# Edge loading split over two DMA queues, and row scaling in the sort phase shared between ScalarE and VectorE

A Trainium2 kernel in raw Bass, reviewed for correctness before it was run.

## The reference

~~~python
import numpy as np
import jax
import jax.numpy as jnp
def _softmax(x, axis=-1):
    return jax.nn.softmax(x, axis=axis)
def _gelu(x):
    return jax.nn.gelu(x, approximate=True)
def _silu(x):
    return jax.nn.silu(x)
def _sigmoid(x):
    return jax.nn.sigmoid(x)
def _layernorm(x, axis=-1, eps=1e-05):
    m = jnp.mean(x, axis=axis, keepdims=True)
    v = jnp.var(x, axis=axis, keepdims=True)
    return (x - m) / jnp.sqrt(v + eps)
def _scatter_add(tgt, idx, src, axis=0):
    return tgt.at[idx].add(src)
def _segment_sum(src, seg, n):
    return jax.ops.segment_sum(src, seg, n)
kernel_name = 'mk_gnn_resnorm_d1_gnn_r32_2a2f4e'
def setup_inputs(seed: int=0):
    np.random.seed(seed)
    _w = jnp.asarray
    def _rec_inputs():
        import jax
        import jax.numpy as jnp
        _gk = jax.random.key(seed)
        x = -0.000202 + 1 * jax.random.normal(jax.random.fold_in(_gk, 1), (50000, 64), jnp.float32)
        _s = jax.random.randint(jax.random.fold_in(_gk, 2), (25000,), 0, 50000, jnp.int32)
        _d = jax.random.randint(jax.random.fold_in(_gk, 3), (25000,), 0, 50000, jnp.int32)
        _loop = jnp.arange(50000, dtype=jnp.int32)
        src = jnp.concatenate([_s, _d, _loop])
        dst = jnp.concatenate([_d, _s, _loop])
        _o = jnp.argsort(dst, stable=True)
        src = src[_o]
        dst = dst[_o]
        return (x, src, dst)
    x, src, dst = _rec_inputs()
    def _L0_gnn_setup():
        import jax, jax.numpy as jnp
        import numpy as np
        N_NODES = 3125
        N_EDGES = 50000
        D = 64
        def _ngcf_conv(x, W1, W2, src, dst, n_nodes):
            ones = jnp.ones(src.shape[0], dtype=x.dtype)
            deg_out = jnp.clip(jax.ops.segment_sum(ones, src, num_segments=n_nodes), 1.0)
            deg_in = jnp.clip(jax.ops.segment_sum(ones, dst, num_segments=n_nodes), 1.0)
            norm = jax.lax.rsqrt(deg_out[src] * deg_in[dst])
            h_src = x[src]
            h_dst = x[dst]
            msg = (h_src @ W1 + h_src * h_dst @ W2) * norm[:, None]
            agg = jax.ops.segment_sum(msg, dst, num_segments=n_nodes)
            return x @ W1 + agg
        key = jax.random.key(seed)
        ks = jax.random.split(key, 8)
        s = 1.0 / np.sqrt(D)
        return {'x': jax.random.normal(ks[0], (N_NODES, D), dtype=jnp.float32), 'edge_src': jax.random.randint(ks[1], (N_EDGES,), 0, N_NODES, dtype=jnp.int32), 'edge_dst': jax.random.randint(ks[2], (N_EDGES,), 0, N_NODES, dtype=jnp.int32), 'W1_1': jax.random.normal(ks[3], (D, D), dtype=jnp.float32) * s, 'W2_1': jax.random.normal(ks[4], (D, D), dtype=jnp.float32) * s, 'W1_2': jax.random.normal(ks[5], (D, D), dtype=jnp.float32) * s, 'W2_2': jax.random.normal(ks[6], (D, D), dtype=jnp.float32) * s}
    _L0_gnn_all = _L0_gnn_setup()
    _L0_gnn_in = {k: v for k, v in _L0_gnn_all.items() if k in ('W1_1', 'W2_1', 'W1_2', 'W2_2')}
    del _L0_gnn_all
    return {'x': x, 'src': src, 'dst': dst, 'L0_gnn_W1_1': _L0_gnn_in['W1_1'], 'L0_gnn_W2_1': _L0_gnn_in['W2_1'], 'L0_gnn_W1_2': _L0_gnn_in['W1_2'], 'L0_gnn_W2_2': _L0_gnn_in['W2_2']}
def reference(x, src, dst, L0_gnn_W1_1, L0_gnn_W2_1, L0_gnn_W1_2, L0_gnn_W2_2):
    import jax
    import jax.numpy as jnp
    def _L0_gnn_ref(x, edge_src, edge_dst, W1_1, W2_1, W1_2, W2_2):
        import jax, jax.numpy as jnp
        import numpy as np
        N_NODES = 3125
        N_EDGES = 50000
        D = 64
        def _ngcf_conv(x, W1, W2, src, dst, n_nodes):
            ones = jnp.ones(src.shape[0], dtype=x.dtype)
            deg_out = jnp.clip(jax.ops.segment_sum(ones, src, num_segments=n_nodes), 1.0)
            deg_in = jnp.clip(jax.ops.segment_sum(ones, dst, num_segments=n_nodes), 1.0)
            norm = jax.lax.rsqrt(deg_out[src] * deg_in[dst])
            h_src = x[src]
            h_dst = x[dst]
            msg = (h_src @ W1 + h_src * h_dst @ W2) * norm[:, None]
            agg = jax.ops.segment_sum(msg, dst, num_segments=n_nodes)
            return x @ W1 + agg
        n = x.shape[0]
        h = _ngcf_conv(x, W1_1, W2_1, edge_src, edge_dst, n)
        h = jax.nn.relu(h)
        h = _ngcf_conv(h, W1_2, W2_2, edge_src, edge_dst, n)
        return h
    x = _layernorm(x + _L0_gnn_ref(x, src, dst, L0_gnn_W1_1, L0_gnn_W2_1, L0_gnn_W1_2, L0_gnn_W2_2), axis=-1)
    return x
_drawn_inputs = setup_inputs
def setup_inputs(seed=0):
    import zlib
    import numpy as np
    out = dict(_drawn_inputs(seed))
    spreads = {}
    factors = {}
    for name, (base, spread) in spreads.items():
        noise = np.random.default_rng([zlib.crc32(name.encode()), seed]).standard_normal(out[name].shape)
        drawn = base * np.exp(spread * noise) if base else spread * noise
        out[name] = jnp.asarray(drawn.astype(out[name].dtype))
    for name, factor in factors.items():
        out[name] = (out[name] * factor).astype(out[name].dtype)
    return out
~~~

## The kernel before

This version passed the check below.

Parts that the change does not touch are left out, as marked.

~~~python
from contextlib import ExitStack
import numpy as np
import concourse.bass as bass
from concourse import mybir
P = 128
N_NODES, D, N_EDGES = 50000, 64, 100000
EPS = 1e-5
F32 = mybir.dt.float32
I32 = mybir.dt.int32
ALU = mybir.AluOpType
ACT = mybir.ActivationFunctionType
AX = mybir.AxisListType
P = 128
GN = 8
GROUP_NODES = GN * P
GROUPS = -(-N_NODES // GROUP_NODES)
TILES = GROUPS * GN
FULL_TILES = N_NODES // P
LAST_ROWS = N_NODES - FULL_TILES * P
CG = GN + 1
CHUNKS = GROUPS * CG
GROUP_SLOTS = CG * P
EB = 7
RUN = EB * P
EP = -(-N_EDGES // RUN)
LAST_RUN = N_EDGES - (EP - 1) * RUN
RAWS = EP * EB
RG = RAWS // GROUPS
HALO = P
WIN = 9
BACK = 4
SPAN = RG // 2 - 1 + WIN
GRID = (GROUPS - 1) * CG + SPAN
NO_EDGE = 65536
FAR = 10000.0
CAP = 2000.0
REACH = [[t for t in (j - 1, j, j + 1) if 0 <= t < GN] for j in range(CG)]
WIDTH = [P * len(r) for r in REACH]
SKIP = [P * (r[0] - (j - 1)) for j, r in enumerate(REACH)]
START = [sum(WIDTH[:j]) for j in range(CG)]
F16 = mybir.dt.float16
BF16 = mybir.dt.bfloat16
assert GROUPS % 2 == 1 and RAWS == GROUPS * RG and RG % 2 == 0 and LAST_RUN > HALO and TILES - FULL_TILES == 2
def runs(e, first, last):
    return e[first * RUN:last * RUN].rearrange("(p j) -> p j", j=RUN)
def place_edges(nc, src, dst, keepers):
    k = keepers
    with ExitStack() as ctx:
        def sb(name, shape, dt=F32):
            return ctx.enter_context(nc.sbuf_tensor("a_" + name, shape, dt))
        def sem(name):
            return ctx.enter_context(nc.semaphore("a_" + name))
        W = HALO + RUN
# ... lines 54 to 59 left out
            sb(n, [EP, RUN]) for n in ("kept_before", "starts", "base", "behind", "slot", "keep", "dev", "degree", "m1", "m2", "col_s", "col_n"))
        place_i, target_i, lane_i, col_i, high_i, low_i = (sb(n, [EP, RUN], I32) for n in ("place_i", "target_i", "lane_i", "col_i", "high_i", "low_i"))
        lane, high, low = (sb(n, [EP, RUN]) for n in ("lane", "high", "low"))
        base_row, carry_row, carry = sb("base_row", [1, EP]), sb("carry_row", [1, EP + 1]), sb("carry", [EP, 1])
        win_s, win_n = sb("win_s", [P, RAWS]), sb("win_n", [P, RAWS])
        bank = [ctx.enter_context(nc.psum_tensor(f"a_bank{i}", [P, 512], F32)) for i in range(8)]
        padded, edges_in, w_in, consts, selected = sem("padded"), sem("edges_in"), sem("w_in"), sem("consts"), sem("selected")
        made, ints_made, floats_made = sem("made"), sem("ints_made"), sem("floats_made")
        base_made, base_up, carry_made, carry_down = sem("base_made"), sem("base_up"), sem("carry_made"), sem("carry_down")
        bytes_made, degree_made, columns_made, dev_made = (sem(n) for n in ("bytes_made", "degree_made", "columns_made", "dev_made"))
        turned, copied = sem("turned"), sem("copied")
        block = ctx.enter_context(nc.Block())
        OWN = slice(HALO, W)
        BEFORE = slice(HALO - 1, W - 1)
        by_raw = lambda a: a.rearrange("q (p b) -> q b p", b=EB)
        ARRAYS = [(high, k.parts[:, :, 0], bytes_made, 1), (low, k.parts[:, :, 1], bytes_made, 1), (degree, k.deg_r[:, :], degree_made, 1),
                  (lane, k.lane_r[:, :], floats_made, 2), (col_s, k.rel_c[:, :, 0], columns_made, 1), (col_n, k.rel_c[:, :, 1], columns_made, 2),
                  (dev, k.parts[:, :, 2], dev_made, 1)]
        BY_DVE = {4: win_s, 5: win_n}
        def halves(a):
            return [(bank[(2 * a + h) % 8], 4 * h, min(4, EB - 4 * h)) for h in range(2)]
        @block.sync
        def _(sp):
            for l in range(2):
                for j in range(2):
                    sp.dma_start(k.wcat[j * D:(j + 1) * D, l, :], k.weights[2 * l + j]).then_inc(w_in, 16)
            sp.wait_ge(padded, 1)
            for e, to in ((dst, d_i), (src, s_i)):
                sp.dma_start(to[0:EP - 1, OWN], runs(e, 0, EP - 1)).then_inc(edges_in, 16)
                sp.dma_start(to[EP - 1:EP, HALO:HALO + LAST_RUN], e[(EP - 1) * RUN:N_EDGES].unsqueeze(0)).then_inc(edges_in, 16)
                sp.dma_start(to[1:EP, 0:HALO], runs(e, 0, EP - 1)[:, RUN - HALO:RUN]).then_inc(edges_in, 16)
            sp.dma_start(d_i[0:EP - 2, W:W + 1], runs(dst, 1, EP - 1)[:, 0:1], allow_slow_non_contiguous=True).then_inc(edges_in, 16)
            sp.dma_start(d_i[EP - 2:EP - 1, W:W + 1], dst[(EP - 1) * RUN:(EP - 1) * RUN + 1].unsqueeze(0)).then_inc(edges_in, 16)
            sp.wait_ge(w_in, 64)
        @block.gpsimd
        def _(pool):
            G = nc.gpsimd
            free = dict(allow_small_or_imprecise_dtypes=True)
            G.memset(k.ident[:, :], 0.0).then_inc(selected, 1)
            G.iota(number[:, :], pattern=[[1, W]], base=1 - HALO, channel_multiplier=RUN, **free).then_inc(consts, 1)
            pool.wait_ge(selected, 1)
            G.affine_select(out=k.ident[:, :], in_=k.ident[:, :], compare_op=ALU.not_equal, fill=1.0,
                            base=0, pattern=[[-1, P]], channel_multiplier=1).then_inc(consts, 1)
            G.iota(win_s[:, :], pattern=[[CG, GROUPS], [1, RG // 2], [0, 2]], base=-BACK, channel_multiplier=0, **free).then_inc(consts, 1)
            G.iota(win_n[:, :], pattern=[[1, RAWS // 2], [0, 2]], base=-BACK, channel_multiplier=0, **free).then_inc(consts, 1)
            G.iota(k.place[:, :], pattern=[[1, 3 * P]], base=0, channel_multiplier=0, **free).then_inc(consts, 1)
            G.iota(k.place16[:, :], pattern=[[1, TILES]], base=0, channel_multiplier=0, **free).then_inc(consts, 1)
            G.iota(k.lane_no[:, :], pattern=[[1, 1]], base=0, channel_multiplier=1, **free).then_inc(consts, 1)
            G.iota(k.lanes[:, :, :], pattern=[[1, P], [0, RG]], base=0, channel_multiplier=0, **free)
        @block.tensor
        def _(pe):
            pe.wait_ge(consts, 7)
            for a, (array, _, ready, value) in enumerate(ARRAYS):
                if a == 3:
                    pe.wait_ge(base_made, 1)
                    nc.tensor.transpose(bank[6][0:1, 0:EP], base[:, RUN - 1:RUN], k.ident[0:EP, 0:EP]).then_inc(base_up, 1)
                    pe.wait_ge(carry_made, 1)
                    nc.tensor.matmul(bank[7][0:EP, 0:1], carry_row[0:1, 0:EP], k.ones[0:1, 0:1], start=True, stop=True).then_inc(carry_down, 1)
                pe.wait_ge(ready, value)
                if a >= 4:
                    pe.wait_ge(copied, a - 3)
                for b0, first, n in halves(a):
                    for b in range(n):
                        last = nc.tensor.transpose(b0[:, b * EP:(b + 1) * EP], array[:, (first + b) * P:(first + b + 1) * P],
                                                   k.ident[0:EP, 0:EP])
                last.then_inc(turned, 1)
        @block.scalar
        def _(act):
            act.wait_ge(edges_in, 128)
            nc.scalar.activation(sf[:, :], s_i[:, :], ACT.Copy).then_inc(floats_made, 1)
            act.wait_ge(ints_made, 1)
            nc.scalar.activation(high[:, :], high_i[:, :], ACT.Copy)
            nc.scalar.activation(low[:, :], low_i[:, :], ACT.Copy).then_inc(bytes_made, 1)
            for a, (_, to, _, _) in enumerate(ARRAYS):
                if a == 3:
# ... lines 135 to 143 left out
        def _(dve):
            V = nc.vector
            n = [0]
            def step(ins):
                n[0] += 1
                ins.then_inc(made, 1)
                dve.wait_ge(made, n[0])
            V.memset(s_i[:, :], 0)
            V.memset(d_i[:, :], NO_EDGE).then_inc(padded, 1)
            V.memset(k.eps[:, :], EPS)
            V.memset(k.ones[:, :], 1.0)
            V.memset(k.tally[:, :], 0.0)
            V.memset(k.extreme[:, :], 0.0)
            V.memset(carry_row[:, :], 0.0)
            dve.wait_ge(consts, 7)
            dve.wait_ge(edges_in, 128)
            step(V.tensor_copy(df[:, :], d_i[:, :]))
            V.tensor_single_scalar(high_i[:, :], s_i[:, OWN], 8, op=ALU.logical_shift_right)
            V.tensor_single_scalar(low_i[:, :], s_i[:, OWN], 255, op=ALU.bitwise_and).then_inc(ints_made, 1)
            V.tensor_single_scalar(place_i[:, :], d_i[:, OWN], GROUP_NODES - 1, op=ALU.bitwise_and)
            step(V.tensor_single_scalar(group_i[:, :], d_i[:, HALO - 1:W], GROUP_NODES.bit_length() - 1, op=ALU.logical_shift_right))
            step(V.tensor_copy(group[:, :], group_i[:, :]))
            dve.wait_ge(floats_made, 1)
            V.tensor_tensor(step_up[:, :], df[:, 1:W + 1], df[:, 0:W], ALU.subtract)
            step(V.tensor_tensor(is_self[:, :], sf[:, :], df[:, 0:W], ALU.is_equal))
            step(V.scalar_tensor_tensor(drop[:, :], step_up[:, :], 0.0, is_self[:, :], ALU.not_equal, ALU.mult))
            step(V.tensor_tensor(drop_no[:, :], drop[:, :], number[:, :], ALU.mult))
            step(V.tensor_tensor_scan(last_drop[:, :], drop_no[:, :], drop_no[:, :], 0.0, ALU.max, ALU.max))
            step(V.tensor_tensor(m1[:, :], number[:, OWN], last_drop[:, BEFORE], ALU.subtract))
            step(V.tensor_tensor(degree[:, :], m1[:, :], drop[:, OWN], ALU.mult))
            V.tensor_scalar(degree[:, :], degree[:, :], CAP, None, ALU.min).then_inc(degree_made, 1)
            V.tensor_tensor(starts[:, :], group[:, 1:RUN + 1], group[:, 0:RUN], ALU.not_equal)
            step(V.scalar_tensor_tensor(kept_before[:, :], number[:, OWN], -1.0, df[:, OWN], ALU.add, ALU.subtract))
# ... lines 177 to 180 left out
            step(V.tensor_copy(base_row[:, :], bank[6][0:1, 0:EP]))
            V.tensor_tensor_scan(carry_row[:, 1:EP + 1], base_row[:, :], base_row[:, :], 0.0, ALU.max, ALU.max).then_inc(carry_made, 1)
            step(V.scalar_tensor_tensor(keep[:, :], df[:, OWN], float(N_NODES), drop[:, OWN], ALU.is_lt, ALU.is_gt))
            V.tensor_tensor(m2[:, :], drop[:, OWN], df[:, OWN], ALU.mult)
# ... lines 185 to 193 left out
            V.tensor_single_scalar(col_i[:, :], target_i[:, :], 7, op=ALU.logical_shift_right)
            V.tensor_single_scalar(lane_i[:, :], target_i[:, :], P - 1, op=ALU.bitwise_and).then_inc(ints_made, 1)
            dve.wait_ge(ints_made, 2)
            V.scalar_tensor_tensor(col_s[:, :], keep[:, :], -FAR, col_i[:, :], ALU.mult, ALU.add).then_inc(columns_made, 1)
            V.scalar_tensor_tensor(col_n[:, :], drop[:, OWN], -FAR, col_i[:, :], ALU.mult, ALU.add).then_inc(columns_made, 1)
            V.tensor_tensor(m2[:, :], dev[:, :], keep[:, :], ALU.subtract)
            V.tensor_scalar(dev[:, :], dev[:, :], CAP, -CAP, ALU.min, ALU.max).then_inc(dev_made, 1)
# ... lines 201 to 210 left out
def sort_edges(nc, x, table, keepers):
    k = keepers
    with ExitStack() as ctx:
        def sb(name, shape, dt=F32):
            return ctx.enter_context(nc.sbuf_tensor("b_" + name, shape, dt))
        def sem(name):
            return ctx.enter_context(nc.semaphore("b_" + name))
        PAIR = 2 * GN
        PAIRS = GROUPS // 2
        grid = sb("grid", [P, 4, GRID])
        hot = sb("hot", [P, 2, P, RG], F16)
        hot_col = sb("hot_col", [P, 2, RG, 2, WIN], F16)
        spread = sb("spread", [P, 2, RG, 4, WIN], F16)
        nil = sb("nil", [P, P], F16)
        src_f, src_i, slane_i, stile_i = sb("src_f", [P, CHUNKS]), sb("src_i", [P, CHUNKS], I32), sb("slane_i", [P, CHUNKS], I32), sb("stile_i", [P, CHUNKS], I32)
        empty, filled, here = sb("empty", [P, CHUNKS]), sb("filled", [P, CHUNKS]), sb("here", [P, TILES])
        root, square = sb("root", [P, TILES]), sb("square", [P, TILES])
        y = sb("y", [P, 2, PAIR, D])
        END = (PAIRS - 1) * PAIR
        y_end = sb("y_end", [P, TILES - END, D])
        whole_bank = [ctx.enter_context(nc.psum_tensor(f"b_bank{i}", [P, 512], F32)) for i in range(2)]
        bank = [b[:, 0:4 * SPAN].rearrange("p (a c) -> p a c", a=4) for b in whole_bank]
        padded, nil_made = sem("padded"), sem("nil_made")
        hots_made, columns_made, spread_made, placed, added, made = sem("hots_made"), sem("columns_made"), sem("spread_made"), sem("placed"), sem("added"), sem("made")
        deg_made, root_made, norm_step, norm_made, scaled = sem("deg_made"), sem("root_made"), sem("norm_step"), sem("norm_made"), sem("scaled")
        src_made, end_scaled, end_out = sem("src_made"), sem("end_scaled"), sem("end_out")
        x_in, out_sem = [sem(f"x_in{j}") for j in range(2)], [sem(f"table_out{j}") for j in range(2)]
        block = ctx.enter_context(nc.Block())
        x_full = x[0:FULL_TILES * P, :].rearrange("(t p) d -> p t d", p=P)
        def rounds(eng, body):
            with eng.Fori(0, PAIRS // 2) as i:
                for j in range(4):
# ... lines 243 to 245 left out
        def _(sp):
            sp.wait_ge(padded, 1)
            def load(j, p):
                sp.dma_start(k.xh[:, bass.ds(p * PAIR, PAIR), :], x_full[:, bass.ds(p * PAIR, PAIR), :]).then_inc(x_in[j], 16)
            for j in range(2):
                load(j, j)
            with sp.Fori(1, PAIRS // 2) as i:
                for j in range(2):
                    sp.wait_ge(x_in[j], 16 * i)
                    sp.nop(nofuse=True)
                    load(j, 2 * i + j)
            sp.wait_ge(x_in[0], 8 * PAIRS)
            sp.dma_start(k.xh[:, PAIR * PAIRS:FULL_TILES, :], x_full[:, PAIR * PAIRS:FULL_TILES, :]).then_inc(x_in[0], 16)
            sp.dma_start(k.xh[0:LAST_ROWS, FULL_TILES, :], x[FULL_TILES * P:N_NODES, :]).then_inc(x_in[0], 16)
        @block.gpsimd
        def _(pool):
            nc.gpsimd.memset(nil[:, :], 0.0).then_inc(nil_made, 1)
            def body(j, g):
                pool.wait_ge(placed, g + 1)
                pool.nop(nofuse=True)
                part = bass.ds(g * RG, RG)
# ... lines 267 to 274 left out
        def _(pe):
            pe.wait_ge(nil_made, 1)
            nil_cols = nil[:, 0:4 * SPAN].rearrange("p (a b) -> p a b", a=4)
            for j in range(2):
                nc.tensor.matmul(bank[j][:, :, :], nil[:, :], nil_cols, start=True, stop=True).then_inc(placed, 1)
            def body(j, g):
                pe.wait_ge(added, g + 1)
                nc.tensor.matmul(bank[j][:, :, :], nil[:, :], nil_cols, start=True, stop=False, skip_group_check=True)
# ... lines 283 to 290 left out
        def _(act):
            A = nc.scalar.activation
            def roots(p, tiles):
                act.wait_ge(deg_made, p + 1)
                act.nop(nofuse=True)
                A(root[:, tiles], k.deg[:, tiles], ACT.Sqrt).then_inc(root_made, 1)
            def rows(j, p):
                act.wait_ge(norm_made, p + 1)
                act.wait_ge(x_in[j], (p - j) * 8 + 16)
                if not isinstance(p, int) or p > 1:
                    act.wait_ge(out_sem[j], (p - j) * 8)
                act.nop(nofuse=True)
                for t in range(PAIR):
                    last = A(y[:, j, t, :], k.xh[:, bass.ds(p * PAIR + t, 1), :].rearrange("p t d -> p (t d)"), ACT.Copy,
                             scale=k.norm[:, bass.ds(p * PAIR + t, 1)])
                last.then_inc(scaled, 1)
            def store(j, p):
                act.wait_ge(scaled, p + 1)
                act.dma_start(table[:, bass.ds(p * (PAIR * D), PAIR * D)], y[:, j].rearrange("p t d -> p (t d)")).then_inc(out_sem[j], 16)
            def pair(p):
                return bass.ds(p * PAIR, PAIR)
            roots(0, pair(0))
            for j in range(2):
                roots(j + 1, pair(j + 1))
                rows(j, j)
# ... lines 316 to 318 left out
                    roots(2 * i + (j + 1), pair(2 * i + (j + 1)))
                    rows(j, 2 * i + j)
                    store(j, 2 * i + j)
            roots(PAIRS - 1, slice(END, TILES))
            rows(0, PAIRS - 2)
            store(0, PAIRS - 2)
            act.wait_ge(end_scaled, 1)
            act.dma_start(table[:, END * D:TILES * D], y_end[:, :, :].rearrange("p t d -> p (t d)")).then_inc(end_out, 16)
            act.wait_ge(src_made, 1)
            A(k.src_tile[:, :], stile_i[:, :], ACT.Copy)
            act.wait_ge(out_sem[0], 8 * PAIRS)
            act.wait_ge(out_sem[1], 8 * PAIRS - 16)
            act.wait_ge(end_out, 16)
        @block.vector
        def _(dve):
            V = nc.vector
            V.memset(k.xh[:, FULL_TILES:TILES, :], 0.0).then_inc(padded, 1)
            V.memset(here[:, :], 0.0).then_inc(added, 1)
            V.memset(grid[:, :, :], 0.0).then_inc(added, 1)
# ... lines 338 to 342 left out
            def columns(j, g):
                if not isinstance(g, int) or g > 1:
                    dve.wait_ge(spread_made, g - 1)
                V.tensor_tensor(hot_col[:, j], k.place16[:, 0:WIN].unsqueeze(1).unsqueeze(1).to_broadcast([P, RG, 2, WIN]),
                                k.rel_c[:, bass.ds(g * RG, RG), :].unsqueeze(3).to_broadcast([P, RG, 2, WIN]), ALU.is_equal).then_inc(columns_made, 1)
            def hots(j, g, half):
                if half == 0:
# ... lines 350 to 355 left out
            def add(j, g):
# ... lines 357 to 360 left out
                V.tensor_tensor(m, m, bank[j][:, 3, :], ALU.add).then_inc(added, 1)
            def norms(p, tiles):
                r, d, q = k.norm[:, tiles], k.deg[:, tiles], square[:, tiles]
                def wait(m):
                    dve.wait_ge(norm_step, p * 5 + m)
                def start():
                    dve.wait_ge(root_made, p + 1)
                    dve.nop(nofuse=True)
                    V.reciprocal(r, root[:, tiles]).then_inc(norm_step, 1)
                def squared():
                    wait(1)
                    V.tensor_tensor(q, r, r, ALU.mult).then_inc(norm_step, 1)
                def times_degree():
                    wait(2)
                    V.tensor_tensor(q, q, d, ALU.mult).then_inc(norm_step, 1)
                def halved():
                    wait(3)
                    V.tensor_scalar(q, q, -0.5, 1.5, ALU.mult, ALU.add).then_inc(norm_step, 1)
                def finished():
                    wait(4)
                    V.tensor_tensor(r, r, q, ALU.mult).then_inc(norm_step, 1)
                    wait(5)
                    V.tensor_tensor(k.norm2[:, tiles], r, r, ALU.mult).then_inc(norm_made, 1)
                return start, squared, times_degree, halved, finished
            nothing = [lambda: None] * 5
            def pair(p):
                return bass.ds(p * PAIR, PAIR)
            def body(i, p, late):
                start, squared = (nothing if p is None else norms(p, pair(p)))[:2]
                times_degree, halved, finished = (nothing if late is None else norms(late, pair(late)))[2:]
                hots(1, 2 * i + 1, 0)
                times_degree()
                hots(1, 2 * i + 1, 1)
                halved()
                add(0, 2 * i)
                finished()
                columns(0, 2 * i + 2)
                if p is not None:
                    dve.wait_ge(added, 2 * i + 3)
                    V.tensor_scalar(k.deg[:, pair(p)], grid[:, 3, bass.ds(p * PAIR + BACK, PAIR)], 1.0, None, ALU.max).then_inc(deg_made, 1)
                hots(0, 2 * i + 2, 0)
                hots(0, 2 * i + 2, 1)
                start()
                add(1, 2 * i + 1)
                squared()
                if not isinstance(i, int) or i < PAIRS - 1:
                    columns(1, 2 * i + 3)
            columns(0, 0)
            for c, (limit, op) in enumerate(((float(HALO), ALU.is_gt), (0.0, ALU.is_lt), (2.0 * P, ALU.is_gt), (0.0, ALU.is_lt))):
# ... lines 410 to 414 left out
            columns(1, 1)
            body(0, None, None)
            body(1, 0, None)
            body(2, 1, 0)
            with dve.Fori(0, PAIRS // 2 - 2) as i:
                for n2 in range(3, 5):
                    body(2 * i + n2, 2 * i + (n2 - 1), 2 * i + (n2 - 2))
            body(PAIRS - 1, PAIRS - 2, PAIRS - 3)
            add(0, GROUPS - 1)
            for norm_op in norms(PAIRS - 2, pair(PAIRS - 2))[2:]:
                norm_op()
            slots, nodes = slice(BACK, BACK + CHUNKS), slice(BACK, BACK + TILES)
            end = slice(END, TILES)
            dve.wait_ge(added, GROUPS + 2)
            V.tensor_scalar(k.deg[:, end], grid[:, 3, BACK + END:BACK + TILES], 1.0, None, ALU.max).then_inc(deg_made, 1)
            last_norms = norms(PAIRS - 1, end)
            step(V.scalar_tensor_tensor(src_f[:, :], grid[:, 0, slots], 256.0, grid[:, 1, slots], ALU.mult, ALU.add))
            step(V.tensor_scalar(src_i[:, :], src_f[:, :], 0.0, float(N_NODES - 1), ALU.max, ALU.min))
            V.tensor_single_scalar(slane_i[:, :], src_i[:, :], P - 1, op=ALU.bitwise_and)
            V.tensor_single_scalar(stile_i[:, :], src_i[:, :], 7, op=ALU.logical_shift_right).then_inc(src_made, 1)
            V.tensor_scalar(empty[:, :], grid[:, 2, slots], 0.0, FAR, ALU.is_equal, ALU.mult)
            for norm_op in last_norms:
                norm_op()
            dve.wait_ge(norm_made, PAIRS)
            dve.wait_ge(x_in[0], 8 * PAIRS + 32)
            dve.wait_ge(x_in[1], 8 * PAIRS)
            V.tensor_tensor(y_end[:, :, :], k.xh[:, END:TILES, :], k.norm[:, END:TILES].unsqueeze(2).to_broadcast([P, TILES - END, D]),
                            ALU.mult).then_inc(end_scaled, 1)
            dve.wait_ge(src_made, 1)
            V.scalar_tensor_tensor(k.row_i[:, :], slane_i[:, :], float(TILES), stile_i[:, :], ALU.mult, ALU.add)
            V.scalar_tensor_tensor(k.rel[:, :], grid[:, 2, slots], k.lane_no[:, :], empty[:, :], ALU.add, ALU.add)
# ... lines 446 to 450 left out
HIST = 3
PARTS = 3
BATCH = 3
NB = CG // BATCH
def layer(nc, l, x, out, tables, flag, keepers):
    k = keepers
    with ExitStack() as ctx:
        def sb(name, shape, dt=F32):
            return ctx.enter_context(nc.sbuf_tensor(f"c{l}_" + name, shape, dt))
        def sem(name):
            return ctx.enter_context(nc.semaphore(f"c{l}_" + name))
        def ps(name, shape):
            return ctx.enter_context(nc.psum_tensor(f"c{l}_" + name, shape, F32))
# ... lines 464 to 498 left out
        PAST = FULL_TILES - (GROUPS - 1) * GN
        def done(eng, s, v):
            if not (isinstance(v, int) and v <= 0):
                eng.wait_ge(s, v)
        def moved(eng, s, g, j, n=16):
            if not isinstance(g, int):
                eng.wait_ge(s, (g - j) * (n // 2) + n)
            elif g >= 0:
                eng.wait_ge(s, (g - j) * (n // 2) + n)
        def steps(eng, body):
            for t in range(4):
                body(t, t % 2)
# ... lines 511 to 515 left out
        def live(t, back):
            return not isinstance(t, int) or 0 <= t - back < GROUPS
        def group(g):
            return bass.ds(g * GN, GN)
        @block.sync
        def _(sp):
            if l == 1:
                sp.wait_ge(cleared, 1)
            def body(t, j):
                if live(t, 3):
                    g, b = t - 3, 1 - j
                    sp.wait_ge(y_made, g + 1)
                    if l == 0:
                        n = GN * PARTS * D
                        sp.dma_start(tables[1][:, bass.ds(g * n, n)], y[:, b].rearrange("p t q d -> p (t q d)")).then_inc(stored[b], 16)
                    elif isinstance(g, int) and g == GROUPS - 1:
                        sp.dma_start(out_full[:, g * GN:FULL_TILES, :], y[:, b, 0:PAST]).then_inc(stored[b], 16)
                        sp.dma_start(out[FULL_TILES * P:N_NODES, :], y[0:LAST_ROWS, b, PAST]).then_inc(stored[b], 16)
                    else:
                        sp.dma_start(out_full[:, group(g), :], y[:, b]).then_inc(stored[b], 16)
                if l == 1 and live(t, 0):
                    done(sp, z_made, t - 1)
# ... lines 538 to 542 left out
                    else:
                        sp.dma_start(res[:, j], x_full[:, group(t), :]).then_inc(res_in[j], 16)
            steps(sp, body)
            sp.wait_ge(stored[0], 16 * (GROUPS // 2 + 1 + l))
            sp.wait_ge(stored[1], 16 * (GROUPS // 2))
        @block.gpsimd
        def _(pool):
            table = tables[l].rearrange("p (t d) -> (p t) d", d=parts * D)
            nc.gpsimd.memset(nil[:, :], 0.0).then_inc(nil_made, 1)
            def body(t, j):
                if live(t, 0):
                    pool.wait_ge(staged, t + 1)
# ... lines 555 to 563 left out
        def _(pe):
# ... lines 565 to 567 left out
            def add_up(t, j, b):
# ... lines 569 to 577 left out
                if b == NB - 1:
                    last.then_inc(summed, 1)
            def body(t, j):
                if live(t, 2):
                    pe.wait_ge(uvt_made, t - 1)
# ... lines 583 to 600 left out
                if l == 1 and isinstance(t, int) and t == GROUPS - 1:
                    nc.tensor.matmul(k.p_count[:, 0:TILES], nil[:, 0:P], nil[:, :], start=False, stop=True, skip_group_check=True).then_inc(counted, 1)
                if l == 1 and isinstance(t, int) and t == GROUPS:
                    pe.wait_ge(tally_made, 1)
# ... lines 605 to 607 left out
        def _(act):
            A = nc.scalar.activation
            def tiles(a, g, n):
                return a[:, bass.ds(g * GN + n, 1)]
            def finish(t, j):
# ... lines 613 to 617 left out
                else:
                    act.wait_ge(centred, g + 1)
                    A(sq[:, :, :], z[:, b], ACT.Square).then_inc(squared, 1)
            def body(t, j):
                if live(t, 3):
                    finish(t, j)
# ... lines 624 to 668 left out
        def _(dve):
            V = nc.vector
            if l == 1:
                V.memset(res[:, :, :, :], 0.0).then_inc(cleared, 1)
            def stage(t, j):
                for b in range(NB):
                    moved(dve, gathered[j][b], t - 2, j, 16 * BATCH)
                dve.nop(nofuse=True)
                V.tensor_copy(row_s[:, j, :], k.row_i[:, bass.ds(t * CG, CG)]).then_inc(staged, 1)
            def select(t, j, chunks):
                if chunks[0] == 0 and live(t, 0):
# ... lines 680 to 699 left out
            def verdict():
                dve.wait_ge(counted, GROUPS + 1)
                V.scalar_tensor_tensor(differs[:, :], k.p_count[:, 0:TILES], 1.0, k.deg[:, :], ALU.add, ALU.not_equal).then_inc(verdict_step, 1)
                dve.wait_ge(verdict_step, 1)
                V.tensor_reduce(k.tally[:, 3:4], differs[:, :], AX.X, ALU.add).then_inc(tally_made, 1)
            def verdict_end():
# ... lines 706 to 714 left out
                V.tensor_copy(flag[:, :], totals[:, 0:1])
            def body(t, j):
                if l == 1 and isinstance(t, int) and t == GROUPS:
                    verdict()
# ... lines 719 to 721 left out
                if live(t, 3):
                    g, b = t - 3, 1 - j
                    if l == 0:
                        dve.wait_ge(mid_made, g + 1)
                        V.tensor_tensor(y[:, b, :, 2, :], rest[:, :, :], y[:, b, :, 1, :], ALU.subtract).then_inc(y_made, 1)
                    else:
                        dve.wait_ge(squared, g + 1)
# ... lines 729 to 751 left out
                if l == 0:
                    select(t + 1, 1 - j, range(5, CG))
                    if live(t, 2):
                        g = t - 2
                        dve.wait_ge(hi_made, g + 1)
                        done(dve, y_made, g)
                        V.tensor_tensor(rest[:, :, :], yf[:, :, :], y[:, j, :, 0, :], ALU.subtract).then_inc(rest_made, 1)
                else:
                    if live(t, 2):
# ... lines 761 to 779 left out
GP = 125
G_CHUNKS = N_EDGES // GP
G_TILES = N_NODES // GP
G_GROUP = 8
G_GROUPS = G_TILES // G_GROUP
assert G_CHUNKS * GP == N_EDGES and G_GROUPS * G_GROUP * GP == N_NODES
G_DRAM = {"g_table": (N_NODES, D), "g_hidden": (N_NODES, D), "g_sums": (N_NODES + GP, D),
          "g_deg0": (N_NODES + GP, 1), "g_deg1": (N_NODES + GP, 1)}
def general_path(nc, x, src, dst, weights, out, dram, run_if):
    with ExitStack() as ctx:
        def sb(name, shape, dt=F32):
            return ctx.enter_context(nc.sbuf_tensor("g_" + name, shape, dt))
        def sem(name):
            return ctx.enter_context(nc.semaphore("g_" + name))
# ... lines 794 to 808 left out
        p_row = ctx.enter_context(nc.psum_tensor("g_p_row", [GP, 512], F32))
        p_sum = ctx.enter_context(nc.psum_tensor("g_p_sum", [GP, 512], F32))
        p_turn = [ctx.enter_context(nc.psum_tensor(f"g_p_turn{h}", [P, 512], F32)) for h in range(2)]
        p_out = ctx.enter_context(nc.psum_tensor("g_p_out", [GP, 512], F32))
# ... lines 813 to 825 left out
        PASSES = [(src, dram["g_deg0"], False), (dst, dram["g_deg1"], False),
                  (dst, dram["g_sums"], True), (dst, dram["g_sums"], True)]
        @block.sync
        def _(sp):
            with run_if(sp):
                for l in range(2):
                    for k in range(2):
                        sp.dma_start(wcat[k * D:(k + 1) * D, l, :], weights[2 * l + k]).then_inc(w_in, 16)
                def keys(n):
                    with sp.Fori(0, G_CHUNKS) as c:
                        sp.dma_start(key_i[:, :], PASSES[n][0][bass.ds(c * GP, GP)].unsqueeze(1)).then_inc(key_in, 16)
                        sp.dma_start(from_i[:, :], src[bass.ds(c * GP, GP)].unsqueeze(1)).then_inc(key_in, 16)
                        sp.wait_ge(added, 16 * c + 16 * (1 + n * G_CHUNKS))
                        sp.nop(nofuse=True)
# ... lines 840 to 868 left out
        def _(pool):
            with run_if(pool):
                nc.gpsimd.memset(ident[:, :], 0.0).then_inc(consts, 1)
                nc.gpsimd.memset(before[:, :], 1.0).then_inc(consts, 1)
                nc.gpsimd.memset(zero[:, :], 0.0).then_inc(consts, 1)
                nc.gpsimd.iota(spare_i[:, :], pattern=[[1, 1]], base=N_NODES, channel_multiplier=1).then_inc(consts, 1)
                pool.wait_ge(consts, 4)
                nc.gpsimd.affine_select(out=ident[:, :], in_=ident[:, :], compare_op=ALU.not_equal, fill=1.0,
                                        base=0, pattern=[[-1, GP]], channel_multiplier=1).then_inc(consts, 1)
                nc.gpsimd.affine_select(out=before[:, :], in_=before[:, :], compare_op=ALU.is_gt, fill=0.0,
                                        base=0, pattern=[[-1, GP]], channel_multiplier=1).then_inc(consts, 1)
                def clear_sums():
                    with pool.Fori(0, G_GROUPS) as g:
# ... lines 882 to 890 left out
                for n, (_, into, gather) in enumerate(PASSES):
# ... lines 892 to 896 left out
                    with pool.Fori(0, G_CHUNKS) as c:
                        if gather:
# ... lines 899 to 901 left out
                            pool.indirect_dma_start(out=rows[:, :], out_offset=None, in_=dram["g_table"],
                                                    in_offset=bass.IndirectOffsetOnAxis(ap=from_i[:, :], axis=0)).then_inc(gathered, 16)
                        pool.wait_ge(total_made, c + (1 + done))
                        pool.nop(nofuse=True)
                        pool.indirect_dma_start(out=into, out_offset=bass.IndirectOffsetOnAxis(ap=to_i[:, :], axis=0),
                                                in_=total[:, 0:D if gather else 1], in_offset=None, compute_op=ALU.add).then_inc(added, 16)
                        pool.wait_ge(added, 16 * c + 16 * (1 + done))
                        pool.nop(nofuse=True)
# ... lines 910 to 956 left out
        def _(dve):
            with run_if(dve):
                V = nc.vector
# ... lines 960 to 972 left out
                def edges(n):
                    done, gather = n * G_CHUNKS, PASSES[n][2]
                    K = 8
# ... lines 976 to 1012 left out
                for l in range(2):
                    edges(2 + l)
                    K = 3 if l == 0 else 7
# ... lines 1016 to 1054 left out
INPUTS = ["x", "src", "dst", "L0_gnn_W1_1", "L0_gnn_W2_1", "L0_gnn_W1_2", "L0_gnn_W2_2"]
def build(nc, x, src, dst, weights, out, dram):
    tables = [dram["table0"], dram["table1"]]
    with ExitStack() as last:
        def keep(name, shape, dt=F32, stack=last):
            return stack.enter_context(nc.sbuf_tensor("k_" + name, shape, dt))
        flag = keep("flag", [1, 1], I32)
        with ExitStack() as ctx:
# ... lines 1063 to 1066 left out
            k.p_count = ctx.enter_context(nc.psum_tensor("k_p_count", [P, 512], F32))
# ... lines 1068 to 1072 left out
def kernel(**inputs):
# ... lines 1074 to 1077 left out
    for name in INPUTS:
        a = np.ascontiguousarray(inputs[name])
        arrays["in_" + name] = a
        aps[name] = nc.dram_tensor("in_" + name, a.shape, mybir.dt.from_np(a.dtype), kind="ExternalInput").ap()
    out = nc.dram_tensor("out", (N_NODES, D), F32, kind="ExternalOutput").ap()
    dram = {n: nc.dram_tensor(n, s, F32, kind="Internal").ap() for n, s in dict(G_DRAM, table0=(P, TILES * D)).items()}
    dram["table1"] = nc.dram_tensor("table1", (P, TILES * PARTS * D), BF16, kind="Internal").ap()
# ... lines 1085 to 1088 left out
~~~

## The change

In `place_edges`, the `dst` and `src` loads get separate semaphores and separate issuing engines, so VectorE can start on `dst` before `src` and the Pool constants are ready. The weights now load last. In `sort_edges`, ScalarE scales 12 of every 16 tiles in a pair and VectorE scales the other four, which shortens the ScalarE chain. The final table store moves from ScalarE to the sync engine.

~~~diff
--- before.py
+++ after.py
@@ -62,9 +62,9 @@
         lane, high, low = (sb(n, [EP, RUN]) for n in ("lane", "high", "low"))
         base_row, carry_row, carry = sb("base_row", [1, EP]), sb("carry_row", [1, EP + 1]), sb("carry", [EP, 1])
         win_s, win_n = sb("win_s", [P, RAWS]), sb("win_n", [P, RAWS])
         bank = [ctx.enter_context(nc.psum_tensor(f"a_bank{i}", [P, 512], F32)) for i in range(8)]
-        padded, edges_in, w_in, consts, selected = sem("padded"), sem("edges_in"), sem("w_in"), sem("consts"), sem("selected")
+        padded, src_in, dst_in, w_in, consts, selected = sem("padded"), sem("src_in"), sem("dst_in"), sem("w_in"), sem("consts"), sem("selected")
         made, ints_made, floats_made = sem("made"), sem("ints_made"), sem("floats_made")
         base_made, base_up, carry_made, carry_down = sem("base_made"), sem("base_up"), sem("carry_made"), sem("carry_down")
         bytes_made, degree_made, columns_made, dev_made = (sem(n) for n in ("bytes_made", "degree_made", "columns_made", "dev_made"))
         turned, copied = sem("turned"), sem("copied")
@@ -77,20 +77,21 @@
                   (dev, k.parts[:, :, 2], dev_made, 1)]
         BY_DVE = {4: win_s, 5: win_n}
         def halves(a):
             return [(bank[(2 * a + h) % 8], 4 * h, min(4, EB - 4 * h)) for h in range(2)]
+        def load(eng, e, to, loaded):
+            eng.dma_start(to[0:EP - 1, OWN], runs(e, 0, EP - 1)).then_inc(loaded, 16)
+            eng.dma_start(to[EP - 1:EP, HALO:HALO + LAST_RUN], e[(EP - 1) * RUN:N_EDGES].unsqueeze(0)).then_inc(loaded, 16)
+            eng.dma_start(to[1:EP, 0:HALO], runs(e, 0, EP - 1)[:, RUN - HALO:RUN]).then_inc(loaded, 16)
         @block.sync
         def _(sp):
+            sp.wait_ge(padded, 1)
+            load(sp, dst, d_i, dst_in)
+            sp.dma_start(d_i[0:EP - 2, W:W + 1], runs(dst, 1, EP - 1)[:, 0:1], allow_slow_non_contiguous=True).then_inc(dst_in, 16)
+            sp.dma_start(d_i[EP - 2:EP - 1, W:W + 1], dst[(EP - 1) * RUN:(EP - 1) * RUN + 1].unsqueeze(0)).then_inc(dst_in, 16)
             for l in range(2):
                 for j in range(2):
                     sp.dma_start(k.wcat[j * D:(j + 1) * D, l, :], k.weights[2 * l + j]).then_inc(w_in, 16)
-            sp.wait_ge(padded, 1)
-            for e, to in ((dst, d_i), (src, s_i)):
-                sp.dma_start(to[0:EP - 1, OWN], runs(e, 0, EP - 1)).then_inc(edges_in, 16)
-                sp.dma_start(to[EP - 1:EP, HALO:HALO + LAST_RUN], e[(EP - 1) * RUN:N_EDGES].unsqueeze(0)).then_inc(edges_in, 16)
-                sp.dma_start(to[1:EP, 0:HALO], runs(e, 0, EP - 1)[:, RUN - HALO:RUN]).then_inc(edges_in, 16)
-            sp.dma_start(d_i[0:EP - 2, W:W + 1], runs(dst, 1, EP - 1)[:, 0:1], allow_slow_non_contiguous=True).then_inc(edges_in, 16)
-            sp.dma_start(d_i[EP - 2:EP - 1, W:W + 1], dst[(EP - 1) * RUN:(EP - 1) * RUN + 1].unsqueeze(0)).then_inc(edges_in, 16)
             sp.wait_ge(w_in, 64)
         @block.gpsimd
         def _(pool):
             G = nc.gpsimd
@@ -124,9 +125,11 @@
                                                    k.ident[0:EP, 0:EP])
                 last.then_inc(turned, 1)
         @block.scalar
         def _(act):
-            act.wait_ge(edges_in, 128)
+            act.wait_ge(padded, 2)
+            load(act, src, s_i, src_in)
+            act.wait_ge(src_in, 48)
             nc.scalar.activation(sf[:, :], s_i[:, :], ACT.Copy).then_inc(floats_made, 1)
             act.wait_ge(ints_made, 1)
             nc.scalar.activation(high[:, :], high_i[:, :], ACT.Copy)
             nc.scalar.activation(low[:, :], low_i[:, :], ACT.Copy).then_inc(bytes_made, 1)
@@ -147,25 +150,26 @@
             def step(ins):
                 n[0] += 1
                 ins.then_inc(made, 1)
                 dve.wait_ge(made, n[0])
-            V.memset(s_i[:, :], 0)
             V.memset(d_i[:, :], NO_EDGE).then_inc(padded, 1)
+            V.memset(s_i[:, :], 0).then_inc(padded, 1)
             V.memset(k.eps[:, :], EPS)
             V.memset(k.ones[:, :], 1.0)
             V.memset(k.tally[:, :], 0.0)
             V.memset(k.extreme[:, :], 0.0)
             V.memset(carry_row[:, :], 0.0)
-            dve.wait_ge(consts, 7)
-            dve.wait_ge(edges_in, 128)
-            step(V.tensor_copy(df[:, :], d_i[:, :]))
+            dve.wait_ge(dst_in, 80)
+            V.tensor_copy(df[:, :], d_i[:, :])
+            V.tensor_single_scalar(place_i[:, :], d_i[:, OWN], GROUP_NODES - 1, op=ALU.bitwise_and)
+            step(V.tensor_single_scalar(group_i[:, :], d_i[:, HALO - 1:W], GROUP_NODES.bit_length() - 1, op=ALU.logical_shift_right))
+            V.tensor_copy(group[:, :], group_i[:, :])
+            V.tensor_tensor(step_up[:, :], df[:, 1:W + 1], df[:, 0:W], ALU.subtract)
+            dve.wait_ge(src_in, 48)
             V.tensor_single_scalar(high_i[:, :], s_i[:, OWN], 8, op=ALU.logical_shift_right)
             V.tensor_single_scalar(low_i[:, :], s_i[:, OWN], 255, op=ALU.bitwise_and).then_inc(ints_made, 1)
-            V.tensor_single_scalar(place_i[:, :], d_i[:, OWN], GROUP_NODES - 1, op=ALU.bitwise_and)
-            step(V.tensor_single_scalar(group_i[:, :], d_i[:, HALO - 1:W], GROUP_NODES.bit_length() - 1, op=ALU.logical_shift_right))
-            step(V.tensor_copy(group[:, :], group_i[:, :]))
+            dve.wait_ge(consts, 7)
             dve.wait_ge(floats_made, 1)
-            V.tensor_tensor(step_up[:, :], df[:, 1:W + 1], df[:, 0:W], ALU.subtract)
             step(V.tensor_tensor(is_self[:, :], sf[:, :], df[:, 0:W], ALU.is_equal))
             step(V.scalar_tensor_tensor(drop[:, :], step_up[:, :], 0.0, is_self[:, :], ALU.not_equal, ALU.mult))
             step(V.tensor_tensor(drop_no[:, :], drop[:, :], number[:, :], ALU.mult))
             step(V.tensor_tensor_scan(last_drop[:, :], drop_no[:, :], drop_no[:, :], 0.0, ALU.max, ALU.max))
@@ -216,8 +220,9 @@
         def sem(name):
             return ctx.enter_context(nc.semaphore("b_" + name))
         PAIR = 2 * GN
         PAIRS = GROUPS // 2
+        ACT_TILES = PAIR - 4
         grid = sb("grid", [P, 4, GRID])
         hot = sb("hot", [P, 2, P, RG], F16)
         hot_col = sb("hot_col", [P, 2, RG, 2, WIN], F16)
         spread = sb("spread", [P, 2, RG, 4, WIN], F16)
@@ -232,9 +237,9 @@
         bank = [b[:, 0:4 * SPAN].rearrange("p (a c) -> p a c", a=4) for b in whole_bank]
         padded, nil_made = sem("padded"), sem("nil_made")
         hots_made, columns_made, spread_made, placed, added, made = sem("hots_made"), sem("columns_made"), sem("spread_made"), sem("placed"), sem("added"), sem("made")
         deg_made, root_made, norm_step, norm_made, scaled = sem("deg_made"), sem("root_made"), sem("norm_step"), sem("norm_made"), sem("scaled")
-        src_made, end_scaled, end_out = sem("src_made"), sem("end_scaled"), sem("end_out")
+        src_made, scaled_too, end_scaled, end_out = sem("src_made"), sem("scaled_too"), sem("end_scaled"), sem("end_out")
         x_in, out_sem = [sem(f"x_in{j}") for j in range(2)], [sem(f"table_out{j}") for j in range(2)]
         block = ctx.enter_context(nc.Block())
         x_full = x[0:FULL_TILES * P, :].rearrange("(t p) d -> p t d", p=P)
         def rounds(eng, body):
@@ -256,8 +261,11 @@
                     load(j, 2 * i + j)
             sp.wait_ge(x_in[0], 8 * PAIRS)
             sp.dma_start(k.xh[:, PAIR * PAIRS:FULL_TILES, :], x_full[:, PAIR * PAIRS:FULL_TILES, :]).then_inc(x_in[0], 16)
             sp.dma_start(k.xh[0:LAST_ROWS, FULL_TILES, :], x[FULL_TILES * P:N_NODES, :]).then_inc(x_in[0], 16)
+            sp.wait_ge(end_scaled, 1)
+            sp.dma_start(table[:, END * D:TILES * D], y_end[:, :, :].rearrange("p t d -> p (t d)")).then_inc(end_out, 16)
+            sp.wait_ge(end_out, 16)
         @block.gpsimd
         def _(pool):
             nc.gpsimd.memset(nil[:, :], 0.0).then_inc(nil_made, 1)
             def body(j, g):
@@ -299,14 +307,15 @@
                 act.wait_ge(x_in[j], (p - j) * 8 + 16)
                 if not isinstance(p, int) or p > 1:
                     act.wait_ge(out_sem[j], (p - j) * 8)
                 act.nop(nofuse=True)
-                for t in range(PAIR):
+                for t in range(ACT_TILES):
                     last = A(y[:, j, t, :], k.xh[:, bass.ds(p * PAIR + t, 1), :].rearrange("p t d -> p (t d)"), ACT.Copy,
                              scale=k.norm[:, bass.ds(p * PAIR + t, 1)])
                 last.then_inc(scaled, 1)
             def store(j, p):
                 act.wait_ge(scaled, p + 1)
+                act.wait_ge(scaled_too, p + 1)
                 act.dma_start(table[:, bass.ds(p * (PAIR * D), PAIR * D)], y[:, j].rearrange("p t d -> p (t d)")).then_inc(out_sem[j], 16)
             def pair(p):
                 return bass.ds(p * PAIR, PAIR)
             roots(0, pair(0))
@@ -321,15 +330,12 @@
                     store(j, 2 * i + j)
             roots(PAIRS - 1, slice(END, TILES))
             rows(0, PAIRS - 2)
             store(0, PAIRS - 2)
-            act.wait_ge(end_scaled, 1)
-            act.dma_start(table[:, END * D:TILES * D], y_end[:, :, :].rearrange("p t d -> p (t d)")).then_inc(end_out, 16)
             act.wait_ge(src_made, 1)
             A(k.src_tile[:, :], stile_i[:, :], ACT.Copy)
             act.wait_ge(out_sem[0], 8 * PAIRS)
             act.wait_ge(out_sem[1], 8 * PAIRS - 16)
-            act.wait_ge(end_out, 16)
         @block.vector
         def _(dve):
             V = nc.vector
             V.memset(k.xh[:, FULL_TILES:TILES, :], 0.0).then_inc(padded, 1)
@@ -384,9 +390,17 @@
                 return start, squared, times_degree, halved, finished
             nothing = [lambda: None] * 5
             def pair(p):
                 return bass.ds(p * PAIR, PAIR)
-            def body(i, p, late):
+            def rows(j, p):
+                dve.wait_ge(norm_step, p * 5 + 5)
+                dve.wait_ge(x_in[j], (p - j) * 8 + 16)
+                if not isinstance(p, int) or p > 1:
+                    dve.wait_ge(out_sem[j], (p - j) * 8)
+                tiles = bass.ds(p * PAIR + ACT_TILES, PAIR - ACT_TILES)
+                V.tensor_tensor(y[:, j, ACT_TILES:PAIR], k.xh[:, tiles, :], k.norm[:, tiles].unsqueeze(2).to_broadcast([P, PAIR - ACT_TILES, D]),
+                                ALU.mult).then_inc(scaled_too, 1)
+            def body(i, p, late, j=0):
                 start, squared = (nothing if p is None else norms(p, pair(p)))[:2]
                 times_degree, halved, finished = (nothing if late is None else norms(late, pair(late)))[2:]
                 hots(1, 2 * i + 1, 0)
                 times_degree()
@@ -399,8 +413,10 @@
                     dve.wait_ge(added, 2 * i + 3)
                     V.tensor_scalar(k.deg[:, pair(p)], grid[:, 3, bass.ds(p * PAIR + BACK, PAIR)], 1.0, None, ALU.max).then_inc(deg_made, 1)
                 hots(0, 2 * i + 2, 0)
                 hots(0, 2 * i + 2, 1)
+                if late is not None:
+                    rows(j, late)
                 start()
                 add(1, 2 * i + 1)
                 squared()
                 if not isinstance(i, int) or i < PAIRS - 1:
@@ -417,13 +433,14 @@
             body(1, 0, None)
             body(2, 1, 0)
             with dve.Fori(0, PAIRS // 2 - 2) as i:
                 for n2 in range(3, 5):
-                    body(2 * i + n2, 2 * i + (n2 - 1), 2 * i + (n2 - 2))
-            body(PAIRS - 1, PAIRS - 2, PAIRS - 3)
+                    body(2 * i + n2, 2 * i + (n2 - 1), 2 * i + (n2 - 2), n2 % 2)
+            body(PAIRS - 1, PAIRS - 2, PAIRS - 3, (PAIRS - 3) % 2)
             add(0, GROUPS - 1)
             for norm_op in norms(PAIRS - 2, pair(PAIRS - 2))[2:]:
                 norm_op()
+            rows(0, PAIRS - 2)
             slots, nodes = slice(BACK, BACK + CHUNKS), slice(BACK, BACK + TILES)
             end = slice(END, TILES)
             dve.wait_ge(added, GROUPS + 2)
             V.tensor_scalar(k.deg[:, end], grid[:, 3, BACK + END:BACK + TILES], 1.0, None, ALU.max).then_inc(deg_made, 1)
~~~

## The check

The check is the build for the chip, then a run in the instruction-level simulator with its race detector on. The run must end, and the outputs must be finite and agree with the reference within bounds. The ways it can end:

A. it passes
B. a data race: two accesses to the same memory (SBUF, PSUM or DRAM) that nothing orders, a PSUM bank conflict among them
C. a semaphore race: a wait that different increments can meet, or an increment or clear that is not ordered with a wait and can change what the wait sees
D. deadlock or hang: instructions wait on each other for ever, whether the build finds the cycle, the simulator stops, or the run times out
E. NaN or inf turns up in an output or on the way
F. wrong values: finite, but they differ from the reference by more than the check allows
G. a read of memory that was never written or still holds another tile's data, or an access out of bounds
H. the build refuses the kernel: no space, an operand or instruction that the hardware rules do not allow, or a check of the builder such as low-precision accumulation
I. the chip stops the program with an error

## The review, before the run

**Edge buffers in `place_edges`.**
- VectorE clears `d_i` (`padded` 1), then `s_i` (`padded` 2). Sync waits for 1 before writing `d_i`, and ScalarE waits for 2 before writing `s_i`.
- `dst_in` receives 3 + 2 DMAs, which is 80, and VectorE waits for 80. `src_in` receives 3, which is 48, and both ScalarE and VectorE wait for 48. Each wait is for the full total, so no partial count can satisfy it.
- The cells that no DMA covers still hold the memset. Both readers are ordered after it through these semaphores.

**VectorE read-after-write with fewer `step` calls.**
- `df` has no step of its own, but `step(... group_i ...)` comes two instructions later on the same in-order engine and is waited for before `step_up` reads `df`. The old code already relied on this: `step_up` was covered by the step on `is_self`.
- `group` is first read at `starts`, after several steps.
- `number` is the first Pool constant VectorE reads, at `drop_no`, after the moved `consts` wait of 7.
- ScalarE produces `sf` without needing `ints_made`, so the `floats_made` wait closes no cycle.

**Count of `scaled_too`.**
- PAIRS is 24. `body(2, 1, 0)` scales pair 0.
- The loop runs 10 trips. It scales pairs 2i+1 with `n2 % 2` = 1 and 2i+2 with 0, which is pairs 1 to 20.
- The last `body` scales pair 21 with j = 1, and `rows(0, PAIRS - 2)` scales pair 22.
- That makes 23 increments for ScalarE's 23 stores, each waiting for p + 1. Buffer parity matches in every case.

**`y` reused while a store is in flight.**
- VectorE writes `y[:, j, 12:16]` and ScalarE writes tiles 0 to 11, so the bytes are disjoint.
- Both wait for `out_sem[j]` at `(p - j) * 8`, which means all earlier stores of that parity. For p = 22 that is 176, or 11 stores (0, 2, …, 20). For p = 21 it is 160, or 10 stores.
- The next store of that parity needs `scaled_too` p + 1, so it cannot raise the semaphore early.

**Inputs of the VectorE rows.**
- `norm_step` at `p * 5 + 5` is the increment on the final `r` multiply. `rows` sits after `finished()` and before the next `start()`, so the value is reached.
- `x_in[j]` at `(p - j) * 8 + 16` matches ScalarE's wait. Sync keeps one load per parity in flight, and its two extra loads on `x_in[0]` wait for 192 first.

**Deadlock.**
- ScalarE runs roots(p+1), rows(p), store(p). VectorE's `rows` for pair q needs store(q−2), which needs `scaled_too` q−1 from an earlier body, plus degrees and norms that are already done.
- `start` of pair q+1 needs roots(q+1), which follows store(q−1). That store needs pair q−1 scaled by VectorE, again an earlier body.
- At the tail, roots(23) waits for `deg_made` 24, which VectorE issues after `rows(0, 22)`. That call needs only store(20), which precedes roots(23) on ScalarE.

**Final store.** Sync issues it after all its loads and waits for `end_out` itself. The columns start at 368·64, exactly where pair 22 ends. ScalarE still waits for `src_made` before reading `stile_i`.

**Shapes and numerics.** The operands are [P, 4, 64], with `norm` broadcast on the last axis as in the existing `y_end` multiply. A dynamic slice followed by a broadcast already appears in `columns`. The arithmetic is the same fp32 product.

**Least trusted place.** VectorE's `rows` has up to three register-valued waits and then a dynamically addressed `tensor_tensor`, without the `nop(nofuse=True)` that ScalarE's `rows` uses.
- `wait(m)` in `norms` already puts a register wait before three dynamic operands.
- The `hi_made` and `y_made` pair in `layer` already stacks two register waits.
- The `y_end` multiply already stacks three waits.
- The form therefore looks legal. The remaining risk is register pressure in the longer VectorE loop body, or some ordering detail in lines not shown.

Chances: A 0.86, B 0.04, C 0.02, D 0.03, E 0.005, F 0.015, G 0.01, H 0.015, I 0.005.

Forecast: A.

## The result

The version passed the check.

## Why

The pass means the build accepted the change, the run ended, the race detector reported nothing and the values agreed. One run was made and no part was left out in turn, so what each line contributes below is read from the code. Every slip named is "not run".

**One semaphore for two clears.** VectorE executes `V.memset(d_i[:, :], NO_EDGE).then_inc(padded, 1)` and then `V.memset(s_i[:, :], 0).then_inc(padded, 1)`. Sync waits for 1 and overwrites `d_i`. ScalarE waits for 2 and overwrites `s_i`. The count 1 means "`d_i` is cleared" only because the two memsets were swapped. With the old order kept, the `s_i` memset would release sync while `d_i` was still being cleared.

**Split load counts.** `dst_in` gets five DMAs, which is 80. `src_in` gets three, which is 48. All waits ask for those totals, so a mix of partial completions cannot satisfy them. A wait of 48 on `dst_in` could have been met by parts of five DMAs in flight.

**Fewer `step` calls.** `df` has no wait of its own. `step(V.tensor_single_scalar(group_i[:, :], ...` follows on the same engine and is waited for before `step_up` reads `df`. The step on `is_self` then covers `group` and `step_up` before `drop` and `starts` read them. The moved `dve.wait_ge(consts, 7)` still precedes `number`, first read at `drop_no`.

**Two writers and one reader of `y[:, j]`.** ScalarE writes tiles 0 to 11 and VectorE tiles 12 to 15, so the writers never overlap. The store waits for both `scaled` and `scaled_too` at p + 1. From p = 2 on, each writer waits for `out_sem[j]` at `(p - j) * 8`, which is all earlier stores of that parity. The next store of that parity cannot start before VectorE's write, so the semaphore never carries two stores at once.

**Count and parity of VectorE's `rows`.** With PAIRS = 24, `body(2, 1, 0)` scales pair 0. Ten loop trips scale pairs 1 to 20, the last `body` scales pair 21, and `rows(0, PAIRS - 2)` scales pair 22. That is 23 increments, and the store of pair 22 waits for 23. Without the tail call, ScalarE would wait for ever at that store. If the last `body` had kept the default `j=0`, pair 21 would have gone to the wrong half of `y`. Its wait would have been `out_sem[0]` at 168, between 160 and 176, which an unfinished store of pair 20 can meet.

**Norms.** `rows` waits for `norm_step` at `p * 5 + 5`, the increment on the last write of `r`. It stands after `finished()`, which has itself waited for that count at `wait(5)`.

**Tail order.** In code order, VectorE has `rows(0, 22)` and then the `deg_made` increment for the last pair. ScalarE has the store of pair 20 before `roots(PAIRS - 1, ...)`. VectorE waits for store 20, and ScalarE's later roots wait for VectorE, so there is no cycle.

**Final store on sync.** `sp.wait_ge(end_scaled, 1)` follows the last two loads. VectorE needs `x_in[0]` at 224 before it makes `end_scaled`, and those loads supply the last 32. Placed before the loads, that wait would have closed a cycle.

The evidence does not settle whether the change is faster, and lines left out, such as the bounds of ScalarE's loop, are only inferred.

## On a chip

The pass says nothing of speed on a chip. The Trainium skill's page on DMA bandwidth and descriptors says that DMAs from sync and ScalarE run on the same 16 engines, and that issuing from several engines saves only sequencer issue time, so the gain from the split load is open. No chip run is shown, so behaviour there beyond the simulator's model rests on nothing shown.

## The review in hindsight

The forecast was right. The deciding step was the count of `scaled_too` with real numbers: pair 0, pairs 1 to 20 in ten trips, then 21 and 22, set against 23 stores with parity checked. Together with `out_sem` at 176 and 160, this closed the hang, the race and the wrong half of `y` in one pass. The tail check on `deg_made` 24 closed the other likely cycle.

Two points are thinner. For the least trusted place, the review cites "The `y_end` multiply already stacks three waits", but those waits have constant values and the operands static slices. That is no precedent for register-valued waits before a dynamically addressed instruction. The `norms` precedent beside it carries that argument better.

The review also states the `padded` values 1 and 2 without saying that the swap of the two memsets is what makes the wait for 1 safe.

## What to carry to other kernels

When part of a producer's work moves to a second engine, count the new semaphore over prologue, loop and tail against every consumer wait, and check that both producers wait for the previous read of the buffer. When one semaphore marks two events in turn, check that the code order of its increments gives each count the meaning its waiter assumes. When several DMAs share a semaphore, check that each wait asks for the full total of all the DMAs that can be in flight on it, leaving out those issued only after a wait for the counted ones: the Trainium skill's page on DMA bandwidth and descriptors says an intermediate value does not tell which bytes have landed.
